# A change to a kernel

A Trainium2 kernel in raw Bass. Each change is traced through the code before it is run; then its result is given, and at the end why.

## The inputs

From the reference program:

~~~python
kernel_name = 'mk_adaln_ffn_d2_seqx_r8_970bf7'
~~~

The reference program's inputs, by name, type and shape:

~~~text
x: float32 [2, 512, 128]
cond_1024: float32 [2, 128]
itok_BxS_2_50255: int32 [2, 512]
L0_cond_weight: float32 [128, 128]
L0_ffn_w1: float32 [512, 128]
L0_ffn_conv_w: float32 [512, 1, 3]
L0_ffn_conv_b: float32 [512]
L0_ffn_w2: float32 [128, 512]
L1_cond_time_maa_k: float32 [128]
L1_cond_time_maa_r: float32 [128]
L1_cond_w_recept: float32 [128, 128]
L1_cond_w_key: float32 [16, 128, 256]
L1_cond_w_value: float32 [16, 256, 128]
L1_ffn_gamma_x: float32 [128]
L1_ffn_gamma_slot: float32 [128]
L1_ffn_slot_embeds: float32 [8, 64, 128]
L1_ffn_w1: float32 [128, 512]
L1_ffn_w2: float32 [512, 128]
~~~

## The kernel

This version passes the check below. Parts that the changes do not touch are left out, as marked.

~~~python
import concourse.bass as bass
from concourse import mybir
from contextlib import ExitStack
def adaln_ffn_depth2_kernel(
    nc: bass.Bass,
    x: bass.AP,
    cond: bass.AP,
    token_ids: bass.AP,
    l0_cond_w: bass.AP,
    l0_w1: bass.AP,
    l0_conv_w: bass.AP,
    l0_conv_b: bass.AP,
# ... lines 13 to 24 left out
):
# ... lines 26 to 31 left out
    X = mybir.AxisListType.X
    P = 128
    B, S, D = x.shape
    H = l0_w1.shape[0]
    E, _, F = w_key.shape
    NS = slot_embeds.shape[0] * slot_embeds.shape[1]
    F1 = l1_w1.shape[1]
    N = B * S
    C = max(4, N // E)
    T = N // P
    TB = S // P
    HC = H // P
    FC = F // P
    JS = NS // P
# ... lines 46 to 48 left out
    HALF = S
# ... lines 50 to 54 left out
    NL = B * (JS + TB)
    assert D == P and S == 512 and N == E * C and EPT == 2 and JS == 4 and TB == 4 and B == 2 and HC == 4
    MAGIC = 12582912.0
    NOWHERE = 4096.0
    IN_SCALE = float(D) ** -0.5
    HASH = 5099 % E
    ctx = ExitStack()
    with ctx:
        def sb(name, shape, dt=fp32):
            return ctx.enter_context(nc.sbuf_tensor(name, shape, dt))
        def sem(name):
            return ctx.enter_context(nc.semaphore(name))
        x_sb = sb("x_sb", [P, T, D])
        w0 = sb("w0", [P, D])
        w1_sb = sb("w1_sb", [P, HC, D])
        w2_sb = sb("w2_sb", [P, H])
# ... lines 71 to 80 left out
        wr = sb("wr", [P, D])
        wkey = sb("wkey", [P, E, F])
        wval = sb("wval", [P, E, FC, D])
        se = sb("se", [P, JS, D])
        v1 = sb("v1", [P, F1])
        v2 = sb("v2", [P, KF, D])
        ident = sb("ident", [P, P])
        ones = sb("ones", [P, P])
# ... lines 89 to 93 left out
        magic = sb("magic", [P, 2])
        neghalf = sb("neghalf", [P, TB])
        ys = sb("ys", [P, 2, B])
        w0sq = sb("w0sq", [P, D])
        dcol = sb("dcol", [P, 2, B])
        ddiag = sb("ddiag", [P, B, P])
        dvec = sb("dvec", [P, B, D])
        xTs = sb("xTs", [P, B, S])
        x1 = sb("x1", [P, T, D])
        xqf = sb("xqf", [P, T, D])
        xqh = sb("xqh", [P, B, S], fp32r)
        xql = sb("xql", [P, B, S], fp32r)
        stat = sb("stat", [P, 12, T])
        beta = sb("beta", [P, 8])
        w1t = sb("w1t", [P, HC, D])
        w2t = sb("w2t", [P, H])
        wq1T = sb("wq1T", [P, H], fp32r)
        wq2T = sb("wq2T", [P, HC, D], bf16)
        conv = sb("conv", [P, 2, S])
        g = sb("g", [P, B, HC, S])
        hr2 = sb("hr2", [P, 2, H])
        hq = sb("hq", [P, 2, HC, P], bf16)
        xn = sb("xn", [P, T, D])
# ... lines 117 to 119 left out
        onehot = sb("onehot", [P, T, E], bf16)
        picked = sb("picked", [P, T, E])
# ... lines 122 to 127 left out
        xT = sb("xT", [P, B, S + 1])
        xk = sb("xk", [P, 2, 2 * P])
        xr = sb("xr", [P, B, S])
        xkh = sb("xkh", [P, 2, P], fp32r)
        xkl = sb("xkl", [P, 2, P], fp32r)
        wrT = sb("wrT", [P, D])
# ... lines 134 to 138 left out
        gate = sb("gate", [P, B, S])
        dx = gate
        zraw = x1[:, :, :].rearrange("p t d -> p (t d)")
        zn = xqf
        zsq = xTs
        conv4 = [conv[:, 0, :], conv[:, 1, :], xTs[:, 0, :], xTs[:, 1, :]]
        zTh = xqh
        zTl = xql
        sen = w1t
        seT = w2t
        seTh = wq1T
        seTl = sb("seTl", [P, NS], fp32r)
        rowsum = sb("rowsum", [P, 3, NL])
        PR = NQ * QUAD * FC * C // S
        prob = hsq[:, :, :, :, :].rearrange("p q a c n -> p (q a c n)").rearrange("p (r n) -> p r n", r=PR)
        dispP = wkey[:, :, :].rearrange("p e f -> p (e f)").rearrange("p (b i n) -> p b i n", b=B, i=TB)
        combP = wval[:, :, :, :].rearrange("p e c d -> p (e c d)").rearrange("p (b j n) -> p b j n", b=B, j=JS)
        slotsT = gate
        hT = g
        proc = slotrow[:, :].rearrange("p (b j d) -> p b j d", b=B, j=JS)
# ... lines 159 to 162 left out
        def bank(k):
            return ps[:, 512 * k:512 * k + 512]
        x_in = [sem(f"x_in{b}") for b in range(B)]
        w0_in = sem("w0_in")
        w1_in = sem("w1_in")
        w2_in = sem("w2_in")
# ... lines 169 to 183 left out
        zTl_ready = sem("zTl_ready")
        zTh_ready = sem("zTh_ready")
# ... lines 186 to 195 left out
        wabs_ready = sem("wabs_ready")
        wsum_ready = sem("wsum_ready")
        beta_ready = sem("beta_ready")
        w1t_ready = sem("w1t_ready")
        w2t_ready = sem("w2t_ready")
        w1T_ready = sem("w1T_ready")
        w2T_ready = sem("w2T_ready")
        wq1_ready = sem("wq1_ready")
# ... lines 204 to 239 left out
        count_ready = sem("count_ready")
        route_ops = sem("route_ops")
# ... lines 242 to 248 left out
        sestat = sem("sestat")
        serms = sem("serms")
        sen_ready = sem("sen_ready")
# ... lines 252 to 258 left out
        hsq_ready = sem("hsq_ready")
        rlog_ready = sem("rlog_ready")
        gate_ready = sem("gate_ready")
        eo_ready = sem("eo_ready")
        eoh_ready = sem("eoh_ready")
# ... lines 264 to 269 stand in the diff
        zn_ready = sem("zn_ready")
        znT_ready = sem("znT_ready")
        zT_ready = sem("zT_ready")
        logit_ready = sem("logit_ready")
        max_ready = sem("max_ready")
# ... lines 275 to 281 left out
        slotsT_ready = sem("slotsT_ready")
# ... lines 283 to 295 left out
        TURNS = []
        for step in range(STEPS):
            if step < T:
                TURNS.append(("G", step))
            if 0 <= step - 2 < T:
# ... lines 301 to 310 stand in the diff
        def tail_bank(kind, n):
            return bank(RING[TURNS.index((kind, n))])
        def wait_tail_bank(pe, kind, n):
            at = TURNS.index((kind, n))
            earlier = [m for m in range(at) if RING[m] == RING[at]]
            if earlier:
                before, m = TURNS[earlier[-1]]
                pe.wait_ge(EMPTIED[before], m + 1)
        def mix_bank(t):
            return bank((4, 5, 7)[t % 3])[:, 0:D]
        def is_dispatch(u):
            return u % (JS + TB) < JS
        def n_dispatch(u):
            return JS * (u // (JS + TB)) + min(u % (JS + TB) + 1, JS)
        def n_combine(u):
            return u + 1 - n_dispatch(u)
        LAG = 3
        block = ctx.enter_context(nc.Block())
        @block.sync
        def _(sp):
# ... lines 331 to 333 left out
            sp.dma_start(w1_sb[:, :, :], l0_w1.rearrange("(c p) d -> p c d", p=P)).then_inc(w1_in, 16)
            sp.dma_start(w2_sb[:, :], l0_w2).then_inc(w2_in, 16)
# ... lines 336 to 339 left out
            sp.dma_start(se[:, :, :], slot_embeds.rearrange("e t d -> (e t) d").rearrange("(j p) d -> p j d", p=P))\
# ... lines 341 to 354 left out
        def _(pool):
            pool.memset(ones[:, :], 1.0).then_inc(const_ready, 1)
            pool.memset(ident[:, :], 0.0).then_inc(const_ready, 1)
            pool.memset(upper[:, :], 1.0).then_inc(const_ready, 1)
            pool.wait_ge(const_ready, 3)
            pool.affine_select(out=ident[:, :], in_=ident[:, :], compare_op=ALU.not_equal, fill=1.0,
# ... lines 361 to 366 left out
            pool.memset(magic[:, 0:1], MAGIC).then_inc(const_ready, 1)
            pool.memset(magic[:, 1:2], -MAGIC).then_inc(const_ready, 1)
            pool.memset(neghalf[:, :], -0.5).then_inc(const_ready, 1)
# ... lines 370 to 372 left out
                      allow_small_or_imprecise_dtypes=True).then_inc(const_ready, 1)
            pool.wait_ge(dcol_ready, 1)
            pool.wait_ge(const_ready, 10)
            pool.tensor_tensor(dcol[:, 1, :], dcol[:, 0, :], neghalf[:, 0:B], ALU.pow).then_inc(drms_ready, 1)
            pool.wait_ge(slot_ready, 1)
# ... lines 378 to 388 stand in the diff
                    pool.wait_ge(disp_added, j + 1)
                pool.tensor_scalar(permT[:, j, :], slotrow[:, :], slot_id[:, j:j + 1], None, ALU.is_equal)\
# ... lines 391 to 398 stand in the diff
        def _(act):
            act.dma_start(crows[:, :], cond).then_inc(cond_in, 16)
            act.dma_start(w0[:, :], l0_cond_w).then_inc(w0_in, 16)
            act.dma_start(ids[:, :], token_ids.rearrange("b (t p) -> (b t) p", p=P)).then_inc(ids_in, 16)
            act.wait_ge(const_ready, 1)
            act.activation(spare[:, 0:1], ones[:, 0:1], ACT.Silu).then_inc(table_in, 1)
            act.wait_ge(xT0_ready, 1)
            act.wait_ge(mod_ops, 2)
            act.activation(xTs[:, 0, :], bank(0), ACT.Copy, scale=ys[:, 0, 0:1]).then_inc(xTs_ready, 1)
            act.wait_ge(drow_ready, 1)
            act.activation(dvec[:, :, :].rearrange("p b d -> p (b d)"), bank(2)[:, 0:B * D], ACT.Copy)\
                .then_inc(dvec_ready, 1)
            act.wait_ge(const_ready, 9)
# ... lines 412 to 430 stand in the diff
                               bias=magic[:, 1:2]).then_inc(wq2_ready, 1)
            def slot_rows(half):
                act.wait_ge(row_ready, half + 1)
                act.activation(slotrow[:, HALF * half:HALF * half + HALF], bank(7), ACT.Copy)\
                    .then_inc(slotrow_ready, 1)
            def centre_tap(k):
# ... lines 437 to 443 left out
                act.activation(conv4[k % 4], h_bank(k), ACT.Identity, bias=cb[:, c:c + 1],
                               scale=cwb[:, c, 1:2]).then_inc(centre_ready, 1)
# ... lines 446 to 448 left out
            def round_hidden(t):
# ... lines 450 to 453 left out
                act.activation(hr2[:, t % 2, :], tail_bank("G", t), ACT.Identity, bias=magic[:, 0:1],
                               scale=stat[:, 5, t:t + 1]).then_inc(hround_ready, 1)
            def take_hidden(t):
# ... lines 457 to 459 left out
                act.activation(hq[:, t % 2, :, :], tail_bank("Q", t).rearrange("p (c n) -> p c n", c=HC),
                               ACT.Identity, bias=magic[:, 1:2]).then_inc(hq_ready, 1)
            def take_xT(q):
                b, o = q // 2, 2 * P * (q % 2)
                act.wait_ge(xnT_ready, q + 1)
                act.activation(xT[:, b, 1 + o:1 + o + 2 * P], tail_bank("N", q)[:, 0:2 * P], ACT.Copy).then_inc(xT_ready, 1)
            def take_xk_hi(t):
# ... lines 467 to 469 left out
                act.activation(xkh[:, t % 2, :], tail_bank("K", t)[:, 0:P], ACT.Copy).then_inc(xkh_ready, 1)
# ... lines 471 to 501 left out
            act.activation(dispT[:, 0:HALF], bank(0), ACT.Copy).then_inc(dispA_ready, 1)
            act.wait_ge(wrT_ready, 1)
            act.activation(wrT[:, :], bank(3)[:, 0:D], ACT.Copy).then_inc(wrTs_ready, 1)
# ... lines 505 to 511 left out
            act.activation(seT[:, :], bank(2), ACT.Copy, scale=beta[:, 3:4]).then_inc(seT_ready, 1)
            for b in range(B):
                act.wait_ge(rlog_ready, b + 1)
                act.activation(gate[:, b, :], bank(b), ACT.Sigmoid).then_inc(gate_ready, 1)
            act.activation(spare[:, 1:2], ones[:, 0:1], ACT.Exp).then_inc(table_in, 1)
            for hf in range(NH):
# ... lines 518 to 531 stand in the diff
            def exponent(u):
                act.wait_ge(max_ready, u + 1)
                if u >= PR:
                    act.wait_ge(probT_ready, u - PR + 1)
                act.activation(prob[:, u % PR, :], bank(u % 4), ACT.Exp, bias=rowsum[:, 0, u:u + 1],
                               accum_out=rowsum[:, 1, u:u + 1]).then_inc(exp_ready, 1)
            def take_dispP(u):
                b, j = u // (JS + TB), u % (JS + TB)
                act.wait_ge(probT_ready, u + 1)
                act.activation(dispP[:, b, :, P * j:P * j + P], bank(4 + u % 2).rearrange("p (i n) -> p i n", i=TB),
                               ACT.Copy).then_inc(dispP_ready, 1)
            for u in range(NL + LAG):
                if u == 3:
                    take_zn_hi(1)
                if u < NL:
                    exponent(u)
                if u >= LAG and is_dispatch(u - LAG):
                    take_dispP(u - LAG)
# ... lines 550 to 555 left out
        def _(dve):
# ... lines 557 to 559 left out
            dve.tensor_scalar(ys[:, 0, :], condT[:, :], IN_SCALE, None, ALU.mult).then_inc(mod_ops, 1)
            dve.wait_ge(mod_ops, 2)
            dve.tensor_tensor(ys[:, 1, :], ys[:, 0, :], ys[:, 0, :], ALU.mult).then_inc(mod_ops, 1)
            dve.wait_ge(w0_in, 16)
            dve.tensor_tensor(w0sq[:, :], w0[:, :], w0[:, :], ALU.mult).then_inc(mod_ops, 1)
# ... lines 565 to 567 left out
            dve.tensor_scalar(idi[:, 1, :], idi[:, 0, :], float(HASH), None, ALU.mult).then_inc(id_ops, 1)
            dve.wait_ge(dsum_ready, 1)
            dve.tensor_scalar(dcol[:, 0, :], bank(5)[:, 0:B], 1e-8, None, ALU.add).then_inc(dcol_ready, 1)
# ... lines 571 to 573 left out
            dve.tensor_scalar(xTs[:, 1, :], bank(1), ys[:, 0, 1:2], None, ALU.mult).then_inc(mod_ops, 1)
            dve.wait_ge(id_ops, 3)
            dve.tensor_copy(idf[:, :], idi[:, 2, :]).then_inc(id_ops, 1)
            dve.wait_ge(const_ready, 7)
            dve.wait_ge(drms_ready, 1)
# ... lines 579 to 596 stand in the diff
                dve.wait_ge(dvec_ready, 1)
                dve.tensor_tensor(x1[:, c, :], bank(3 + b).rearrange("p (t d) -> p t d", t=TB),
                                  dvec[:, b, :].unsqueeze(1).to_broadcast([P, TB, D]), ALU.mult)\
                    .then_inc(x1_ready, 1)
                dve.wait_ge(x1_ready, b + 1)
                dve.tensor_reduce(stat[:, 0, c], x1[:, c, :], X, ALU.max, apply_absolute_value=True)\
                    .then_inc(xstat, 1)
            def scale_of(b, part):
                c = slice(TB * b, TB * b + TB)
                if part == 0:
                    dve.wait_ge(xstat, 3 * b + 1)
                    dve.tensor_scalar(stat[:, 1, c], stat[:, 0, c], 1e-5, 1.0 / 127.0, ALU.max, ALU.mult)\
                        .then_inc(xstat, 1)
                else:
                    dve.wait_ge(xstat, 3 * b + 2)
                    dve.reciprocal(stat[:, 2, c], stat[:, 1, c]).then_inc(xstat, 1)
            def rescale(b):
                for t in range(TB * b, TB * b + TB):
                    if b == 0:
                        dve.wait_ge(xround, t + 1)
                    else:
                        dve.wait_ge(xround_act, t - TB + 1)
                    dve.tensor_scalar(xqf[:, t, :], xqf[:, t, :], MAGIC, stat[:, 1, t:t + 1],
                                      ALU.subtract, ALU.mult).then_inc(xq_ready, 1)
# ... lines 621 to 637 stand in the diff
                    .then_inc(xround, 1)
            rescale(0)
# ... lines 640 to 645 stand in the diff
            scale_of(1, 0)
            dve.wait_ge(route_ops, 2)
            dve.tensor_scalar(route[:, 1, :], route[:, 0, :], float(C), NOWHERE, ALU.is_gt, ALU.mult)\
                .then_inc(route_ops, 1)
# ... lines 650 to 669 stand in the diff
                dve.tensor_scalar(stat[:, 10, 0:JS], stat[:, 11, 0:JS], 1e-24, None, ALU.max).then_inc(sestat, 1)
            def columns():
                dve.wait_ge(vcols_ready, 1)
                dve.tensor_copy(xT[:, :, 0:1], condT[:, :].unsqueeze(2)).then_inc(edge_ready, 1)
                dve.tensor_scalar(beta[:, 2:3], gx[:, :], float(D) ** 0.5, None, ALU.mult).then_inc(gam_ready, 1)
                dve.tensor_scalar(beta[:, 3:4], gs[:, :], gx[:, :], float(D), ALU.mult, ALU.mult).then_inc(gam_ready, 1)
            def outer_tap(k, first):
                c, h, cv = k % HC, h_bank(k), conv4[k % 4]
                if first:
                    dve.wait_ge(centre_ready, k + 1)
                    dve.scalar_tensor_tensor(cv[:, 1:S], h[:, 0:S - 1], cwb[:, c, 0:1], cv[:, 1:S],
                                             ALU.mult, ALU.add).then_inc(taps_done, 1)
                else:
                    dve.wait_ge(taps_done, 2 * k + 1)
                    dve.scalar_tensor_tensor(cv[:, 0:S - 1], h[:, 1:S], cwb[:, c, 2:3], cv[:, 0:S - 1],
                                             ALU.mult, ALU.add).then_inc(taps_done, 1)
            def hidden_scale(t, part):
                if part == 0:
                    dve.wait_ge(gT_ready, t + 1)
                    dve.tensor_reduce(stat[:, 4, t:t + 1], tail_bank("G", t), X, ALU.max,
                                      apply_absolute_value=True).then_inc(hstat, 1)
                elif part == 1:
                    dve.wait_ge(hstat, 4 * t + 1)
                    dve.tensor_scalar(stat[:, 7, t:t + 1], stat[:, 4, t:t + 1], 1e-5, 1.0 / 127.0,
                                      ALU.max, ALU.mult).then_inc(hstat, 1)
                else:
                    dve.wait_ge(hstat, 4 * t + 2)
                    dve.reciprocal(stat[:, 5, t:t + 1], stat[:, 7, t:t + 1]).then_inc(hstat, 1)
                    dve.tensor_scalar(stat[:, 6, t:t + 1], stat[:, 7, t:t + 1], beta[:, 5:6], None, ALU.mult)\
                        .then_inc(hstat, 1)
            def residual(t):
                dve.wait_ge(o_ready, t + 1)
                dve.wait_ge(hstat, 4 * t + 4)
                dve.scalar_tensor_tensor(xn[:, t, :], tail_bank("O", t)[:, 0:D], stat[:, 6, t:t + 1], x_sb[:, t, :],
                                         ALU.mult, ALU.add).then_inc(xn_ready, 1)
            def token_shift(q):
# ... lines 706 to 710 left out
                dve.tensor_tensor(dx[:, b, o:o + 2 * P], xT[:, b, o:o + 2 * P], cur, ALU.subtract).then_inc(dx_ready, 1)
# ... lines 712 to 714 left out
                dve.scalar_tensor_tensor(xk[:, q % 2, :], dx[:, b, o:o + 2 * P], mk[:, :], cur, ALU.mult, ALU.add)\
                    .then_inc(xk_ready, 1)
            def gate_input(b):
                dve.scalar_tensor_tensor(xr[:, b, :], dx[:, b, :], mr[:, :], xT[:, b, 1:S + 1], ALU.mult, ALU.add)\
                    .then_inc(xr_ready, 1)
            def take_xk_lo(t):
                dve.wait_ge(xkh_ready, t + 1)
                dve.tensor_tensor(xkl[:, t % 2, :], tail_bank("K", t)[:, 0:P], xkh[:, t % 2, :], ALU.subtract)\
                    .then_inc(xkl_ready, 1)
            def outer_taps(k):
# ... lines 725 to 743 stand in the diff
                    hidden_scale(s, 0)
                    hidden_scale(s, 1)
                if 0 <= s - 2 < T:
                    residual(s - 2)
                if s < T:
                    hidden_scale(s, 2)
                if 0 <= s - 5 < T:
                    take_xk_lo(s - 5)
                if k < NCH:
                    outer_taps(k)
# ... lines 754 to 759 stand in the diff
                gate_input(b)
            for q in range(NQ):
                dve.wait_ge(hrel_ready, q + 1)
                dve.tensor_tensor(hsq[:, q, :, :, :].rearrange("p a c n -> p (a c n)"), hrel[:, q % 2, :],
                                  bank(4 + q), ALU.mult).then_inc(hsq_ready, 1)
# ... lines 765 to 767 left out
            dve.tensor_tensor(seTl[:, :], seT[:, :], seTh[:, :], ALU.subtract).then_inc(seT_halves, 1)
            for hf in range(NH):
                dve.wait_ge(eoh_ready, hf + 1)
                hs = slice(HALF * hf, HALF * hf + HALF)
                dve.tensor_tensor(eol[:, hs], bank(2 + hf), eoh[:, hs], ALU.subtract).then_inc(eol_ready, 1)
            def gated(b):
# ... lines 774 to 794 stand in the diff
                if u == 4:
                    take_zn_lo(1)
                if u < NL:
                    dve.wait_ge(logit_ready, u + 1)
                    dve.tensor_reduce(rowsum[:, 0, u:u + 1], bank(u % 4), X, ALU.max, negate=True)\
                        .then_inc(max_ready, 1)
                if 2 <= u < NL + 2:
                    v = u - 2
                    dve.wait_ge(exp_ready, v + 1)
                    dve.reciprocal(rowsum[:, 2, v:v + 1], rowsum[:, 1, v:v + 1]).then_inc(den_ready, 1)
                    if is_dispatch(v):
                        dve.wait_ge(den_ready, v + 1)
                        dve.tensor_scalar(prob[:, v % PR, :], prob[:, v % PR, :], rowsum[:, 2, v:v + 1], None,
                                          ALU.mult).then_inc(prob_ready, 1)
                v = u - LAG
                if v >= 0 and not is_dispatch(v):
                    b, i = v // (JS + TB), v % (JS + TB) - JS
# ... lines 812 to 818 stand in the diff
                dve.wait_ge(down_ready, b + 1)
                dve.tensor_copy(proc[:, b, :, :], bank(6).rearrange("p (j d) -> p j d", j=JS)).then_inc(proc_ready, 1)
                for i in range(TB):
                    t = TB * b + i
                    u = (JS + TB) * b + JS + i
                    dve.wait_ge(mix_ready, t + 1)
                    dve.wait_ge(den_ready, u + 1)
                    dve.scalar_tensor_tensor(res[:, t, :], mix_bank(t), rowsum[:, 2, u:u + 1],
                                             xn[:, t, :], ALU.mult, ALU.add).then_inc(res_ready, 1)
        @block.tensor
        def _(pe):
            mm = nc.tensor.matmul
            turn = nc.tensor.transpose
            pe.wait_ge(const_ready, 6)
            pe.wait_ge(cond_in, 16)
            turn(bank(6)[:, 0:B], crows[:, :], ident[0:B, 0:B]).then_inc(condT_ready, 1)
            for b in range(B):
                pe.wait_ge(x_in[b], 16)
                for i in range(TB):
                    last = turn(bank(b)[:, P * i:P * i + P], x_sb[:, TB * b + i, :], ident[:, :])
                last.then_inc(xT0_ready, 1)
            pe.wait_ge(mod_ops, 4)
            mm(bank(5)[:, 0:B], w0sq[:, :], ys[:, 1, :], start=True, stop=True).then_inc(dsum_ready, 1)
            def modulated(b):
# ... lines 843 to 846 left out
                for i in range(TB):
                    last = mm(bank(3 + b)[:, D * i:D * i + D], xTs[:, b, P * i:P * i + P], w0[:, :],
                              start=True, stop=True)
                last.then_inc(modl_ready, 1)
            modulated(0)
            pe.wait_ge(id_ops, 4)
            turn(bank(7)[:, 0:T], idf[:, :], ident[0:T, 0:T]).then_inc(ecolT_ready, 1)
# ... lines 854 to 862 stand in the diff
            mm(cnt, upper[:, :], oh, start=True, stop=False)
            for k in range(1, T):
                last = mm(cnt[:, E * k:T * E], onesb[:, :], oh[:, 0:(T - k) * E], start=False, stop=(k == T - 1))
            last.then_inc(count_ready, 1)
            def turn_xq(b):
                pe.wait_ge(xq_ready, TB * (b + 1))
                for i in range(TB):
                    last = turn(bank((0, 4)[b])[:, P * i:P * i + P], xqf[:, TB * b + i, :], ident[:, :])
                last.then_inc(xqT_ready, 1)
            turn_xq(0)
            pe.wait_ge(w1t_ready, 2)
# ... lines 874 to 879 stand in the diff
            def turn_w2():
                pe.wait_ge(w2t_ready, 2)
                for c in range(HC):
                    last = turn(bank(6)[:, P * c:P * c + P], w2t[:, P * c:P * c + P], ident[:, :])
                last.then_inc(w2T_ready, 1)
            def slot_rows(half):
# ... lines 886 to 890 left out
                mm(bank(7), ones[:, :], diag[:, TB * half:TB * half + TB, :].rearrange("p t n -> p (t n)"),
                   start=True, stop=True).then_inc(row_ready, 1)
            def hidden(k):
                b, c = k // HC, k % HC
                if k == 0:
                    pe.wait_ge(wq1_ready, 1)
# ... lines 897 to 901 left out
                mm(h_bank(k), wq1T[:, P * c:P * c + P], xqh[:, b, :], start=True, stop=False)
                mm(h_bank(k), wq1T[:, P * c:P * c + P], xql[:, b, :], start=False, stop=True)\
                    .then_inc(h_ready, 1)
            def turn_g(t):
                b, i = t // TB, t % TB
                pe.wait_ge(g_ready, HC * (b + 1))
                if t == 0:
                    pe.wait_ge(slotrow_ready, NH)
                    pe.wait_ge(vcols_ready, 1)
                wait_tail_bank(pe, "G", t)
                for c in range(HC):
                    last = turn(tail_bank("G", t)[:, P * c:P * c + P], g[:, b, c, P * i:P * i + P], ident[:, :])
                last.then_inc(gT_ready, 1)
            def turn_hq(t):
                pe.wait_ge(hround_ready, t + 1)
                wait_tail_bank(pe, "Q", t)
                for c in range(HC):
                    last = turn(tail_bank("Q", t)[:, P * c:P * c + P], hr2[:, t % 2, P * c:P * c + P],
                                ident[:, :])
                last.then_inc(hqT_ready, 1)
            def down0(t):
# ... lines 923 to 926 left out
                for c in range(HC):
                    last = mm(tail_bank("O", t)[:, 0:D], hq[:, t % 2, c, :], wq2T[:, c, :], start=(c == 0), stop=(c == HC - 1))
                last.then_inc(o_ready, 1)
            def turn_xn(q):
                pe.wait_ge(xn_ready, 2 * (q + 1))
                wait_tail_bank(pe, "N", q)
                for i in range(2):
                    last = turn(tail_bank("N", q)[:, P * i:P * (1 + i)], xn[:, 2 * q + i, :], ident[:, :])
                last.then_inc(xnT_ready, 1)
            def turn_xk(t):
                pe.wait_ge(xk_ready, t // 2 + 1)
                wait_tail_bank(pe, "K", t)
                turn(tail_bank("K", t)[:, 0:P], xk[:, (t // 2) % 2, P * (t % 2):P * (t % 2) + P], ident[:, :])\
                    .then_inc(xkT_ready, 1)
            def dispatch(t):
                pe.wait_ge(perm_ready, t + 1)
                pe.wait_ge(xkl_ready, t + 1)
                for half in range(NH):
                    pm = one_hot(t)[:, HALF * half:HALF * half + HALF]
                    mm(bank(half), xkh[:, t % 2, :], pm, start=(t == 0), stop=False)
                for half in range(NH):
                    pm = one_hot(t)[:, HALF * half:HALF * half + HALF]
                    last = mm(bank(half), xkl[:, t % 2, :], pm, start=False, stop=(t == T - 1))
# ... lines 950 to 980 stand in the diff
            last.then_inc(senT_ready, 1)
            pe.wait_ge(wr_in, 16)
            turn(bank(3)[:, 0:D], wr[:, :], ident[:, :]).then_inc(wrT_ready, 1)
            pe.wait_ge(key_in, 16)
            pe.wait_ge(hq_ready, T)
            for q in range(NQ):
# ... lines 987 to 990 left out
                for a in range(QUAD):
                    e = QUAD * q + a
                    for c in range(FC):
                        o = (FC * a + c) * C
                        last = mm(bank(4 + q)[:, o:o + C], wkey[:, e, P * c:P * c + P], dispT[:, C * e:C * e + C],
# ... lines 996 to 1000 left out
            for b in range(B):
                mm(bank(b), wrT[:, :], xr[:, b, :], start=True, stop=True).then_inc(rlog_ready, 1)
            pe.wait_ge(val_in, 16)
            pe.wait_ge(seT_ready, 1)
            for j in range(J):
                for a in range(EPT):
                    e = EPT * j + a
                    pe.wait_ge(hsq_ready, e // QUAD + 1)
                    eo = bank(2 + j // TB)[C * a:C * a + C, D * (j % TB):D * (j % TB) + D]
                    for c in range(FC):
                        last = mm(eo, hsq[:, e // QUAD, e % QUAD, c, :], wval[:, e, c, :],
# ... lines 1012 to 1015 left out
            pe.wait_ge(hsq_ready, NQ)
            def turn_zraw(b):
                pe.wait_ge(z_ready, b + 1)
                for i in range(TB):
# ... lines 1020 to 1042 stand in the diff
                if is_dispatch(u):
                    o = P * k
                    (wh, wl), (mh, ml) = (seTh[:, o:o + P], seTl[:, o:o + P]), (zTh[:, b, :], zTl[:, b, :])
                else:
# ... lines 1047 to 1054 stand in the diff
                    pe.wait_ge(prob_ready, n_dispatch(u))
                if u >= 2:
                    if is_dispatch(u - 2):
                        pe.wait_ge(dispP_ready, n_dispatch(u - 2))
                    else:
                        pe.wait_ge(combP_ready, n_combine(u - 2))
                for i in range(4):
                    last = turn(bank(4 + u % 2)[:, P * i:P * i + P], prob[:, u % PR, P * i:P * i + P], ident[:, :])
                last.then_inc(probT_ready, 1)
# ... lines 1064 to 1074 stand in the diff
                pe.wait_ge(slotsT_ready, b + 1)
                for k in range(KF):
                    n = KF * b + k
                    if n >= 4:
                        pe.wait_ge(hT_ready, n - 3)
                    mm(bank(n % 4), v1[:, P * k:P * k + P], slotsT[:, b, :], start=True, stop=True)\
                        .then_inc(up_ready, 1)
            def down1(b):
                pe.wait_ge(hT_ready, KF * (b + 1))
                if b == 0:
                    pe.wait_ge(slotsT_ready, B)
                else:
                    pe.wait_ge(proc_ready, b)
                for j in range(JS):
                    for k in range(KF):
                        last = mm(bank(6)[:, D * j:D * j + D], hT[:, b, k, P * j:P * j + P], v2[:, k, :],
                                  start=(k == 0), stop=(k == KF - 1))
                last.then_inc(down_ready, 1)
            def combine(b):
                pe.wait_ge(proc_ready, b + 1)
                pe.wait_ge(combP_ready, TB * (b + 1))
                for i in range(TB):
                    t = TB * b + i
                    if t >= 3:
                        pe.wait_ge(res_ready, t - 2)
                    for j in range(JS):
# ... lines 1101 to 1108 stand in the diff
                    logits(u)
                if u >= LAG:
                    turn_prob(u - LAG)
                if u == 2:
# ... lines 1113 to 1121 stand in the diff
            down1(1)
            combine(1)
_INS = ['x', 'cond_1024', 'itok_BxS_2_50255', 'L0_cond_weight', 'L0_ffn_w1', 'L0_ffn_conv_w', 'L0_ffn_conv_b',
        'L0_ffn_w2', 'L1_cond_time_maa_k', 'L1_cond_time_maa_r', 'L1_cond_w_recept', 'L1_cond_w_key',
        'L1_cond_w_value', 'L1_ffn_gamma_x', 'L1_ffn_gamma_slot', 'L1_ffn_slot_embeds', 'L1_ffn_w1', 'L1_ffn_w2']
_OUTS = [((2, 512, 128), 'float32')]
def kernel(**inputs):
# ... lines 1129 to 1134 left out
    for name in _INS:
        a = _np.ascontiguousarray(inputs[name])
        arrays[f"in_{name}_dram"] = a
        args.append(nc.dram_tensor(f"in_{name}_dram", a.shape, _mybir.dt.from_np(a.dtype), kind="ExternalInput").ap())
    for i, (shape, dtype) in enumerate(_OUTS):
        dt = _mybir.dt.from_np(_np.dtype(dtype))
        args.append(nc.dram_tensor(f"out_{i}_dram", shape, dt, kind="ExternalOutput").ap())
# ... lines 1142 to 1145 left out
~~~

## The check

Each version is built for the chip and then run in the instruction-level simulator with its race detector on. The run must end, and the outputs must be finite and agree with the reference within bounds. A version can fail by a data race, a semaphore race, a deadlock, NaN or inf, wrong values, a read of memory that it has not written, or a refusal by the build. The simulator fills memory that was never written with NaN and refuses most reads of bytes that still belong to an earlier tile.

## Change 1, to the kernel above

~~~diff
--- before.py
+++ after.py
@@ -264,6 +264,7 @@
         eol_ready = sem("eol_ready")
         y_ready = sem("y_ready")
         z_ready = sem("z_ready")
+        zsq_ready = sem("zsq_ready")
         zsum_ready = sem("zsum_ready")
         zclip_ready = sem("zclip_ready")
         zrms_ready = sem("zrms_ready")
@@ -301,10 +302,12 @@
                 TURNS.append(("O", step - 2))
             if 0 <= step - 1 < T:
                 TURNS.append(("Q", step - 1))
-            if 0 <= step - 5 < T:
+            if 0 <= step - 5 < T and step % 2 == 0:
                 TURNS.append(("K", step - 5))
             if lag_of_pair(step) is not None:
                 TURNS.append(("N", lag_of_pair(step)))
+            if 0 <= step - 5 < T and step % 2 == 1:
+                TURNS.append(("K", step - 5))
         EMPTIED = {"G": hround_ready, "Q": hq_ready, "O": xn_ready, "N": xT_ready, "K": xkl_ready}
         FOUR = TURNS.index(("G", 4))
         RING = [4 + n % 4 if n < FOUR else (2, 3, 4, 5, 6, 7)[(n - FOUR) % 6] for n in range(len(TURNS))]
@@ -378,11 +381,11 @@
             pool.wait_ge(const_ready, NCONST)
             pool.tensor_tensor(diag[:, :, :], ident[:, :].unsqueeze(1).to_broadcast([P, T, P]),
                                route[:, 3, :].unsqueeze(2).to_broadcast([P, T, P]), ALU.mult).then_inc(diag_ready, 1)
-            pool.wait_ge(sestat, 2)
-            pool.tensor_tensor(rowsum[:, 2, 0:JS], stat[:, 10, 0:JS], neghalf[:, 0:JS], ALU.pow).then_inc(serms, 1)
             for t in range(T):
                 pool.tensor_scalar(one_hot(t), iota_s[:, :], route[:, 3, t:t + 1], None, ALU.is_equal)\
                     .then_inc(perm_ready, 1)
+            pool.wait_ge(sestat, 2)
+            pool.tensor_tensor(rowsum[:, 2, 0:JS], stat[:, 10, 0:JS], neghalf[:, 0:JS], ALU.pow).then_inc(serms, 1)
             pool.wait_ge(slotrow_ready, NH)
             for j in range(J):
                 if j >= NP:
@@ -391,8 +394,6 @@
                     .then_inc(permT_ready, 1)
             for b in range(B):
                 c = slice(TB * b, TB * b + TB)
-                pool.wait_ge(zsum_ready, TB * (b + 1))
-                pool.tensor_scalar(stat[:, 8, c], stat[:, 0, c], 1e-24, None, ALU.max).then_inc(zclip_ready, 1)
                 pool.wait_ge(zclip_ready, b + 1)
                 pool.tensor_tensor(stat[:, 9, c], stat[:, 8, c], neghalf[:, :], ALU.pow).then_inc(zrms_ready, 1)
         @block.scalar
@@ -412,19 +413,17 @@
             act.wait_ge(beta_ready, 2)
             act.activation(w1t[:, :, :].rearrange("p c d -> p (c d)"), w1_sb[:, :, :].rearrange("p c d -> p (c d)"),
                            ACT.Identity, bias=magic[:, 0:1], scale=beta[:, 6:7]).then_inc(w1t_ready, 1)
-            act.wait_ge(w2_in, 16)
-            act.activation(w2t[:, :], w2_sb[:, :], ACT.Identity, bias=magic[:, 0:1], scale=beta[:, 7:8])\
-                .then_inc(w2t_ready, 1)
             def take_xq_hi(b):
                 act.wait_ge(xqT_ready, b + 1)
                 act.activation(xqh[:, b, :], bank((0, 4)[b]), ACT.Copy).then_inc(xqh_ready, 1)
-            act.wait_ge(w1T_ready, 1)
-            act.activation(wq1T[:, :], bank(5), ACT.Identity, bias=magic[:, 1:2]).then_inc(wq1_ready, 1)
             take_xq_hi(0)
             for t in range(TB, T):
                 act.wait_ge(xstat, 6)
                 act.activation(xqf[:, t, :], x1[:, t, :], ACT.Identity, bias=magic[:, 0:1],
                                scale=stat[:, 2, t:t + 1]).then_inc(xround_act, 1)
+            act.wait_ge(beta_ready, 4)
+            act.activation(w2t[:, :], w2_sb[:, :], ACT.Identity, bias=magic[:, 0:1], scale=beta[:, 7:8])\
+                .then_inc(w2t_ready, 1)
             def take_w2():
                 act.wait_ge(w2T_ready, 1)
                 act.activation(wq2T[:, :, :], bank(6).rearrange("p (c d) -> p c d", c=HC), ACT.Identity,
@@ -518,14 +517,11 @@
                 act.wait_ge(eo_ready, hf + 1)
                 act.activation(eoh[:, HALF * hf:HALF * hf + HALF], bank(2 + hf), ACT.Copy).then_inc(eoh_ready, 1)
             def z_squares(b):
-                act.wait_ge(zT_ready, b + 1)
-                for i in range(TB):
-                    t = TB * b + i
-                    act.activation(zsq[:, b, P * i:P * i + P], bank(6 + b)[:, P * i:P * i + P], ACT.Square,
-                                   accum_out=stat[:, 0, t:t + 1]).then_inc(zsum_ready, 1)
+                act.wait_ge(z_ready, b + 1)
+                act.activation(zsq[:, b, :], zraw[:, S * b:S * b + S], ACT.Square).then_inc(zsq_ready, 1)
             def take_zn_hi(b):
                 act.wait_ge(znT_ready, b + 1)
-                act.activation(zTh[:, b, :], bank(6 + b), ACT.Copy).then_inc(zTh_ready, 1)
+                act.activation(zTh[:, b, :], bank((3, 7)[b]), ACT.Copy).then_inc(zTh_ready, 1)
             z_squares(0)
             take_zn_hi(0)
             z_squares(1)
@@ -579,18 +575,15 @@
             for b in range(B):
                 dve.tensor_scalar(ddiag[:, b, :], ident[:, :], dcol[:, 1, b:b + 1], None, ALU.mult)\
                     .then_inc(ddiag_ready, 1)
+            dve.wait_ge(w1_in, 16)
+            dve.tensor_reduce(beta[:, 0:1], w1_sb[:, :, :].rearrange("p c d -> p (c d)"), X, ALU.add,
+                              apply_absolute_value=True).then_inc(wabs_ready, 1)
             dve.wait_ge(ecolT_ready, 1)
             dve.tensor_copy(ecol[:, :], bank(7)[:, 0:T]).then_inc(ecol_ready, 1)
             dve.wait_ge(ecol_ready, 1)
             dve.tensor_tensor(onehot[:, :, :], ecol[:, :].unsqueeze(2).to_broadcast([P, T, E]),
                               iota_e[:, :].unsqueeze(1).to_broadcast([P, T, E]), ALU.is_equal)\
                 .then_inc(onehot_ready, 1)
-            dve.wait_ge(w1_in, 16)
-            dve.tensor_reduce(beta[:, 0:1], w1_sb[:, :, :].rearrange("p c d -> p (c d)"), X, ALU.add,
-                              apply_absolute_value=True).then_inc(wabs_ready, 1)
-            dve.wait_ge(w2_in, 16)
-            dve.tensor_reduce(beta[:, 1:2], w2_sb[:, :], X, ALU.add, apply_absolute_value=True)\
-                .then_inc(wabs_ready, 1)
             def demodulate(b):
                 c = slice(TB * b, TB * b + TB)
                 dve.wait_ge(modl_ready, b + 1)
@@ -621,17 +614,16 @@
             def take_xq_lo(b):
                 dve.wait_ge(xqh_ready, b + 1)
                 dve.tensor_tensor(xql[:, b, :], bank((0, 4)[b]), xqh[:, b, :], ALU.subtract).then_inc(xql_ready, 1)
+            def weight_scale(n):
+                dve.wait_ge(wsum_ready, n + 1)
+                dve.tensor_scalar(beta[:, 4 + n:5 + n], bank(6)[:, 0:1], 1.0 / (H * D), 1e-5, ALU.mult, ALU.max)\
+                    .then_inc(beta_ready, 1)
+                dve.wait_ge(beta_ready, 2 * n + 1)
+                dve.reciprocal(beta[:, 6 + n:7 + n], beta[:, 4 + n:5 + n]).then_inc(beta_ready, 1)
             demodulate(0)
-            dve.wait_ge(wsum_ready, 1)
-            dve.tensor_scalar(beta[:, 4:6], bank(6)[:, 0:2], 1.0 / (H * D), 1e-5, ALU.mult, ALU.max)\
-                .then_inc(beta_ready, 1)
+            weight_scale(0)
             scale_of(0, 0)
-            dve.wait_ge(beta_ready, 1)
-            dve.reciprocal(beta[:, 6:8], beta[:, 4:6]).then_inc(beta_ready, 1)
             scale_of(0, 1)
-            dve.wait_ge(count_ready, 1)
-            dve.tensor_tensor(picked[:, :, :], bank(7)[:, P:2 * P].rearrange("p (t e) -> p t e", t=T),
-                              onehot[:, :, :], ALU.mult).then_inc(route_ops, 1)
             dve.wait_ge(xstat, 3)
             for t in range(TB):
                 dve.tensor_scalar(xqf[:, t, :], x1[:, t, :], stat[:, 2, t:t + 1], MAGIC, ALU.mult, ALU.add)\
@@ -640,6 +632,15 @@
             dve.wait_ge(w1t_ready, 1)
             w1tf = w1t[:, :, :].rearrange("p c d -> p (c d)")
             dve.tensor_scalar(w1tf, w1tf, MAGIC + 1.0, MAGIC - 1.0, ALU.min, ALU.max).then_inc(w1t_ready, 1)
+            dve.wait_ge(w2_in, 16)
+            dve.tensor_reduce(beta[:, 1:2], w2_sb[:, :], X, ALU.add, apply_absolute_value=True)\
+                .then_inc(wabs_ready, 1)
+            dve.wait_ge(w1T_ready, 1)
+            dve.tensor_scalar(wq1T[:, :], bank(5), MAGIC, None, ALU.subtract).then_inc(wq1_ready, 1)
+            take_xq_lo(0)
+            dve.wait_ge(count_ready, 1)
+            dve.tensor_tensor(picked[:, :, :], bank(7)[:, P:2 * P].rearrange("p (t e) -> p t e", t=T),
+                              onehot[:, :, :], ALU.mult).then_inc(route_ops, 1)
             demodulate(1)
             dve.wait_ge(route_ops, 1)
             dve.tensor_reduce(route[:, 0, :], picked[:, :, :], X, ALU.add).then_inc(route_ops, 1)
@@ -650,20 +651,19 @@
             scale_of(1, 1)
             dve.scalar_tensor_tensor(route[:, 2, :], ecol[:, :], float(C), route[:, 0, :], ALU.mult, ALU.add)\
                 .then_inc(route_ops, 1)
-            take_xq_lo(0)
+            weight_scale(1)
             dve.wait_ge(route_ops, 4)
             dve.scalar_tensor_tensor(route[:, 3, :], route[:, 1, :], -1.0, route[:, 2, :], ALU.add, ALU.add)\
                 .then_inc(slot_ready, 1)
-            dve.wait_ge(w2t_ready, 1)
-            dve.tensor_scalar(w2t[:, :], w2t[:, :], MAGIC + 1.0, MAGIC - 1.0, ALU.min, ALU.max).then_inc(w2t_ready, 1)
             dve.wait_ge(conv_in, 16)
             dve.tensor_scalar(cwb[:, :, :], cw[:, :, :], beta[:, 4:5], None, ALU.mult).then_inc(cwb_ready, 1)
             dve.wait_ge(vecT_ready, 1)
             dve.tensor_copy(vcols[:, :], bank(7)[:, 2 * P:2 * P + HC + 4]).then_inc(vcols_ready, 1)
             def slot_norms():
                 dve.wait_ge(se_in, 16)
+                dve.wait_ge(w1T_ready, 1)
                 for j in range(JS):
-                    sq = dve.scalar_tensor_tensor(xn[:, j, :], se[:, j, :], 1.0, se[:, j, :], ALU.mult, ALU.mult,
+                    sq = dve.scalar_tensor_tensor(sen[:, j, :], se[:, j, :], 1.0, se[:, j, :], ALU.mult, ALU.mult,
                                                   accum_out=stat[:, 11, j:j + 1])
                 sq.then_inc(sestat, 1)
                 dve.wait_ge(sestat, 1)
@@ -725,19 +725,15 @@
                 outer_tap(k, True)
                 outer_tap(k, False)
             outer_taps(0)
+            dve.wait_ge(w2t_ready, 1)
+            dve.tensor_scalar(w2t[:, :], w2t[:, :], MAGIC + 1.0, MAGIC - 1.0, ALU.min, ALU.max).then_inc(w2t_ready, 1)
             rescale(1)
             outer_taps(1)
-            slot_norms()
+            take_xq_lo(1)
             outer_taps(2)
-            take_xq_lo(1)
             outer_taps(3)
             columns()
             outer_taps(4)
-            dve.wait_ge(serms, 1)
-            dve.wait_ge(w1T_ready, 1)
-            for j in range(JS):
-                dve.tensor_scalar(sen[:, j, :], se[:, j, :], rowsum[:, 2, j:j + 1], None, ALU.mult)\
-                    .then_inc(sen_ready, 1)
             for s in range(STEPS):
                 k = HC + 1 + s
                 if s < T:
@@ -754,6 +750,13 @@
                 q = lag_of_pair(s)
                 if q is not None:
                     token_shift(q)
+                if s == 3:
+                    slot_norms()
+                if s == T + 1:
+                    dve.wait_ge(serms, 1)
+                    for j in range(JS):
+                        dve.tensor_scalar(sen[:, j, :], se[:, j, :], rowsum[:, 2, j:j + 1], None, ALU.mult)\
+                            .then_inc(sen_ready, 1)
             dve.wait_ge(disp_added, T)
             dve.tensor_copy(dispT[:, HALF:N], bank(1)).then_inc(dispV_ready, 1)
             for b in range(B):
@@ -774,21 +777,28 @@
                 dve.wait_ge(y_ready, b + 1)
                 dve.wait_ge(gate_ready, b + 1)
                 dve.tensor_tensor(zraw[:, S * b:S * b + S], bank(4 + b), gate[:, b, :], ALU.mult).then_inc(z_ready, 1)
+            def clip_norm(b):
+                dve.wait_ge(zsum_ready, b + 1)
+                dve.tensor_scalar(stat[:, 8, TB * b:TB * b + TB], bank(4 + b)[:, 0:TB], 1e-24, None, ALU.max)\
+                    .then_inc(zclip_ready, 1)
             def normalise(b):
+                dve.wait_ge(zT_ready, b + 1)
                 dve.wait_ge(zrms_ready, b + 1)
                 for t in range(TB * b, TB * b + TB):
                     dve.tensor_scalar(zn[:, t, :], bank(6 + b)[:, P * (t % TB):P * (t % TB) + P],
                                       stat[:, 9, t:t + 1], None, ALU.mult).then_inc(zn_ready, 1)
             def take_zn_lo(b):
                 dve.wait_ge(zTh_ready, b + 1)
-                dve.tensor_tensor(zTl[:, b, :], bank(6 + b), zTh[:, b, :], ALU.subtract).then_inc(zTl_ready, 1)
+                dve.tensor_tensor(zTl[:, b, :], bank((3, 7)[b]), zTh[:, b, :], ALU.subtract).then_inc(zTl_ready, 1)
             gated(0)
+            clip_norm(0)
+            gated(1)
             normalise(0)
-            gated(1)
+            clip_norm(1)
             take_zn_lo(0)
             def take_slots(b):
                 dve.wait_ge(slots_ready, b + 1)
-                dve.tensor_scalar(slotsT[:, b, :], bank(6), beta[:, 2:3], None, ALU.mult).then_inc(slotsT_ready, 1)
+                dve.tensor_scalar(slotsT[:, b, :], bank(6 + b), beta[:, 2:3], None, ALU.mult).then_inc(slotsT_ready, 1)
             for u in range(NL + LAG):
                 if u == 2:
                     normalise(1)
@@ -812,7 +822,7 @@
                     dve.wait_ge(probT_ready, v + 1)
                     dve.tensor_copy(combP[:, b, :, P * i:P * i + P],
                                     bank(4 + v % 2).rearrange("p (j n) -> p j n", j=JS)).then_inc(combP_ready, 1)
-                if u == 2 * (JS + TB) - 1:
+                if u == 2 * (JS + TB) - 2:
                     take_slots(0)
             take_slots(1)
             for b in range(B):
@@ -854,9 +864,13 @@
             pe.wait_ge(ddiag_ready, B)
             mm(bank(2)[:, 0:B * D], ones[:, :], ddiag[:, :, :].rearrange("p b n -> p (b n)"),
                start=True, stop=True).then_inc(drow_ready, 1)
+            def weight_sum(n):
+                pe.wait_ge(wabs_ready, n + 1)
+                if n:
+                    pe.wait_ge(beta_ready, n)
+                mm(bank(6)[:, 0:1], ones[:, :], beta[:, n:n + 1], start=True, stop=True).then_inc(wsum_ready, 1)
+            weight_sum(0)
             modulated(1)
-            pe.wait_ge(wabs_ready, 2)
-            mm(bank(6)[:, 0:2], ones[:, :], beta[:, 0:2], start=True, stop=True).then_inc(wsum_ready, 1)
             pe.wait_ge(onehot_ready, 1)
             cnt = bank(7)[:, P:2 * P]
             oh = onehot[:, :, :].rearrange("p t e -> p (t e)")
@@ -874,6 +888,7 @@
             for c in range(HC):
                 last = turn(bank(5)[:, P * c:P * c + P], w1t[:, c, :], ident[:, :])
             last.then_inc(w1T_ready, 1)
+            weight_sum(1)
             pe.wait_ge(vec_in, 16 * 5)
             pe.wait_ge(route_ops, 1)
             turn(bank(7)[:, 2 * P:2 * P + HC + 4], vrows[:, :], ident[0:HC + 4, 0:HC + 4]).then_inc(vecT_ready, 1)
@@ -950,31 +965,34 @@
                 last.then_inc(disp_added, 1)
             hidden(0)
             hidden(1)
-            turn_w2()
             hidden(2)
             hidden(3)
+            turn_w2()
             turn_xq(1)
             slot_rows(0)
             hidden(4)
             slot_rows(1)
+            turn_g(0)
             hidden(5)
             hidden(6)
             for s in range(STEPS):
                 if HC + 3 + s < NCH:
                     hidden(HC + 3 + s)
-                if s < T:
+                if 1 <= s < T:
                     turn_g(s)
                 if 0 <= s - 2 < T:
                     down0(s - 2)
                 if 0 <= s - 1 < T:
                     turn_hq(s - 1)
-                if 0 <= s - 5 < T:
+                if 0 <= s - 5 < T and s % 2 == 0:
                     turn_xk(s - 5)
                 q = lag_of_pair(s)
                 if q is not None:
                     turn_xn(q)
                 if 0 <= s - 6 < T:
                     dispatch(s - 6)
+                if 0 <= s - 5 < T and s % 2 == 1:
+                    turn_xk(s - 5)
             pe.wait_ge(sen_ready, JS)
             for j in range(JS):
                 last = turn(bank(2)[:, P * j:P * j + P], sen[:, j, :], ident[:, :])
@@ -1020,23 +1038,30 @@
                     o = S * b + P * i
                     last = turn(bank(6 + b)[:, P * i:P * i + P], zraw[:, o:o + P], ident[:, :])
                 last.then_inc(zT_ready, 1)
+            def z_sums(b):
+                pe.wait_ge(zsq_ready, b + 1)
+                for i in range(TB):
+                    last = mm(bank(4 + b)[:, i:i + 1], zsq[:, b, P * i:P * i + P], ones[:, 0:1], start=True, stop=True)
+                last.then_inc(zsum_ready, 1)
             for b in range(B):
                 for j in range(J):
                     pe.wait_ge(eol_ready, j // TB + 1)
                     w = permT[:, j, S * b:S * b + S]
                     mm(bank(4 + b), eoh[:, D * j:D * j + D], w, start=(j == 0), stop=False)
                     last = mm(bank(4 + b), eol[:, D * j:D * j + D], w, start=False, stop=(j == J - 1))
+                    if b == 1 and j == 1:
+                        turn_zraw(0)
                     if b == 1 and j == 2:
-                        turn_zraw(0)
+                        z_sums(0)
                 last.then_inc(y_ready, 1)
             def turn_z(b):
-                pe.wait_ge(zn_ready, TB * (b + 1))
                 for i in range(TB):
-                    last = turn(bank(6 + b)[:, P * i:P * i + P], zn[:, TB * b + i, :], ident[:, :])
+                    pe.wait_ge(zn_ready, TB * b + i + 1 if b == 0 else TB * (b + 1))
+                    last = turn(bank((3, 7)[b])[:, P * i:P * i + P], zn[:, TB * b + i, :], ident[:, :])
                 last.then_inc(znT_ready, 1)
             def logits(u):
                 b, k = u // (JS + TB), u % (JS + TB)
-                pe.wait_ge(zTl_ready, b + 1)
+                pe.wait_ge(zTh_ready, b + 1)
                 pe.wait_ge(seT_halves, 2)
                 if u >= 4:
                     pe.wait_ge(exp_ready, u - 3)
@@ -1047,8 +1072,13 @@
                     o = P * (k - JS)
                     (wh, wl), (mh, ml) = (zTh[:, b, o:o + P], zTl[:, b, o:o + P]), (seTh[:, :], seTl[:, :])
                 mm(bank(u % 4), wh, mh, start=True, stop=False)
-                mm(bank(u % 4), wh, ml, start=False, stop=False)
-                mm(bank(u % 4), wl, mh, start=False, stop=True).then_inc(logit_ready, 1)
+                if is_dispatch(u):
+                    mm(bank(u % 4), wl, mh, start=False, stop=False)
+                    pe.wait_ge(zTl_ready, b + 1)
+                    mm(bank(u % 4), wh, ml, start=False, stop=True).then_inc(logit_ready, 1)
+                else:
+                    mm(bank(u % 4), wh, ml, start=False, stop=False)
+                    mm(bank(u % 4), wl, mh, start=False, stop=True).then_inc(logit_ready, 1)
             def turn_prob(u):
                 pe.wait_ge(exp_ready, u + 1)
                 if is_dispatch(u):
@@ -1064,11 +1094,8 @@
             def slots(b, i):
                 if i == 0:
                     pe.wait_ge(dispP_ready, JS * (b + 1))
-                    if b == 0:
-                        pe.wait_ge(zTl_ready, B)
-                    else:
-                        pe.wait_ge(slotsT_ready, b)
-                last = mm(bank(6), zn[:, TB * b + i, :], dispP[:, b, i, :], start=(i == 0), stop=(i == TB - 1))
+                    pe.wait_ge(zn_ready if b == 0 else zTl_ready, (T, B)[b])
+                last = mm(bank(6 + b), zn[:, TB * b + i, :], dispP[:, b, i, :], start=(i == 0), stop=(i == TB - 1))
                 if i == TB - 1:
                     last.then_inc(slots_ready, 1)
             def up1(b):
@@ -1101,8 +1128,9 @@
                         last = mm(mix_bank(t), combP[:, b, j, P * i:P * i + P], proc[:, b, j, :],
                                   start=(j == 0), stop=(j == JS - 1))
                     last.then_inc(mix_ready, 1)
+            z_sums(1)
+            turn_zraw(1)
             turn_z(0)
-            turn_zraw(1)
             pe.wait_ge(v_in, 32)
             for u in range(NL + LAG):
                 if u < NL:
@@ -1113,9 +1141,9 @@
                     turn_z(1)
                 if JS + TB < u <= JS + TB + TB:
                     slots(0, u - JS - TB - 1)
+                if u >= NL + LAG - TB:
+                    slots(1, u - (NL + LAG - TB))
             up1(0)
-            for i in range(TB):
-                slots(1, i)
             up1(1)
             down1(0)
             combine(0)
~~~

### Trace

1. The hunks in order:
   - New semaphore `zsq_ready`.
   - TURNS: K moves behind N at odd steps.
   - Pool: `serms` moves behind `one_hot`; the clip into `stat[:, 8]` goes.
   - Act: the w2t rounding moves later behind `beta_ready` 4; the wq1T write goes.
   - Act: `z_squares` reads zraw; `take_zn_hi` reads bank 3 or 7.
   - DVE: the w1 sum moves up and the w2 sum moves down.
   - DVE: `weight_scale(n)`, wq1T on DVE, picked and `take_xq_lo(0)` moved.
   - DVE: `slot_norms` uses sen as scratch; the w2t clamp, `take_xq_lo(1)` and the sen scaling move.
   - DVE tail: `clip_norm`, new banks for zn and slots, `take_slots(0)` one turn earlier.
   - PE: `weight_sum(n)`, `turn_w2` and `turn_g(0)` moved, odd `turn_xk` after dispatch.
   - PE tail: `z_sums`, split logits, slots in bank 6+b, new order after the y loop.

2. Weight scales. Can `beta_ready` stall? PE `weight_sum(0)` waits `wabs_ready` 1, set by the moved w1 reduction. `weight_scale(0)` raises `beta_ready` to 1, then 2; Act's w1t waits 2. DVE clamps w1t, reduces w2 (`wabs_ready` 2), then waits `w1T_ready` 1. PE gives that before `weight_sum(1)`, which needs `wabs_ready` 2 and `beta_ready` 1. `weight_scale(1)` then gives 3 and 4, releasing Act's w2t. Bank 6 column 0 is rewritten only after `pe.wait_ge(beta_ready, n)`, hence after DVE read it. The dropped `act.wait_ge(w2_in, 16)` is covered: `beta_ready` 4 follows DVE's own `dve.wait_ge(w2_in, 16)`.

3. wq1T on DVE: bank 5 in PSUM to an fp32r SBUF tile, one PSUM input, behind `w1T_ready` 1. The values are -1, 0 or 1. PE waits `wq1_ready` 1 in `hidden(0)`. Legal and ordered.

4. `slot_norms` writes sen, which is w1t. Is w1t still needed? Its last readers are the four transposes ending in `w1T_ready`, and `dve.wait_ge(w1T_ready, 1)` stands in front. The scaling at s = 9 waits `serms` 1, which follows the `sestat` chain. Pool now waits `sestat` 2 after all T `one_hot` writes, so dispatch does not hang on it.

5. `turn_w2` and `turn_g(0)`. The clamp now follows `outer_taps(0)`, and `turn_g(0)` stands before `hidden(5)`. Whether Act's order of centre taps, `take_w2` and silu suits this lies in omitted lines 471 to 501; this stays undecided and carries no weight. Bank 6 itself is safe: w2T waits on w2t, which follows the scale read.

6. TURNS. At odd s, PE runs G, O, Q, K, matching the list. In the steady state K(s-5) takes the bank six turns back, that of Q(s-2), guarded by `hq_ready`. Act can give that no later than DVE's token shift of the same pair runs. No cycle appears here.

7. `z_sums` geometry. zraw is [D, tokens]; `mm(bank(4 + b)[:, i:i + 1], zsq[:, b, P * i:P * i + P], ones[:, 0:1], ...)` gives [128, 1] sums over D, one column per i. The four columns are disjoint and nothing accumulates, so each start clearing the bank's bits does no harm, as the Trainium skill's PSUM page describes `first_mm`. Bank 4 is rewritten after `z_ready` 1 and `zsq_ready` 1, so after DVE's `gated(0)` read it. The open group sits in bank 5.

8. First trip of the z chain. PE finishes b = 0: `y_ready` 1. DVE `gated(0)`: `z_ready` 1. PE at b = 1, j = 1 runs `turn_zraw(0)`. Act `z_squares(0)` waits `z_ready` 1 and gives `zsq_ready` 1. At j = 2 PE runs `z_sums(0)`, giving `zsum_ready` 1. The loop ends with `y_ready` 2. DVE `clip_norm(0)` gives `zclip_ready` 1, and Pool gives `zrms_ready` 1. DVE `gated(1)` gives `z_ready` 2; `normalise(0)` gives `zn_ready` 4. All of this proceeds.

9. Second trip. After the loop PE runs `z_sums(1)`, `turn_zraw(1)`, `turn_z(0)`, in that order. `z_sums(1)` begins with `pe.wait_ge(zsq_ready, b + 1)`, so it needs 2. Who raises it? Only `z_squares(b)`, once per call. Act's calls are the unchanged context `z_squares(0)`, `take_zn_hi(0)`, `z_squares(1)`. Act must pass `take_zn_hi(0)` first, whose `act.wait_ge(znT_ready, b + 1)` needs 1.

10. Who raises `znT_ready`? Only `turn_z`, at `last.then_inc(znT_ready, 1)`. Is there an earlier `turn_z(0)`? The y loop calls only `turn_zraw(0)` and `z_sums(0)`; `turn_z(1)` stands at u == 2, later still. So `turn_z(0)` is behind `z_sums(1)` on PE. Before the change PE ran `turn_z(0)` first and then `turn_zraw(1)`, and Act's order matched that. Now PE waits for `zsq_ready` 2 from Act, and Act waits for `znT_ready` 1 from PE.

11. Could an unseen line break the ring? Act's hunk covers old lines 518 to 531 in full, ending at `z_squares(1)`, and `zsq_ready` is a new name appearing only in changed lines. Each engine passes its own waits in program order. DVE cannot help: it runs on to `clip_norm(1)`, which waits `zsum_ready` 2, and Pool waits `zclip_ready` 2. The cycle holds on every schedule.

12. Remaining places. The split logits wait `zTh_ready`, then `zTl_ready` before the zTl read in the dispatch form. In the combine form zTl is a stationary operand; its `zTl_ready` value was already awaited by the same b's dispatch turns. Slots in bank 6 and 7 wait on `zn_ready` T or `zTl_ready` B; bank 7's zn readers are done by then.

13. Weighing: no printed line gives a race or wrong value ahead of the z chain. The cycle of steps 9 to 11 is certain and comes before the first logits. The forecast is a deadlock: PE at `z_sums(1)`, Act at `take_zn_hi(0)`, DVE at `clip_norm(1)`.

Verdict before the run: it deadlocks (chance of passing: 2 in 100).

### Result

The version deadlocked.

~~~text
DeadlockException: Deadlock detected!
simulate(): machine quiescent with 54 timeline(s) still parked — deadlock:
  core 0 I-123: parked on SemWait { wait: SyncWait { sync_type: semaphore, id: 205, ant_name: Some("zclip_ready"), wait_mode: sem_ge_imm, wait_value: Some(2), wait_reg: None }, receive_overhead_ns: 35 }
  core 0 I-1326: parked on SemWait { wait: SyncWait { sync_type: semaphore, id: 203, ant_name: Some("zsq_ready"), wait_mode: sem_ge_imm, wait_value: Some(2), wait_reg: None }, receive_overhead_ns: 29 }
  core 0 I-308: parked on SemWait { wait: SyncWait { sync_type: semaphore, id: 208, ant_name: Some("znT_ready"), wait_mode: sem_ge_imm, wait_value: Some(1), wait_reg: None }, receive_overhead_ns: 8 }
~~~

## Trying a fix

Steps 9 to 11 found this ring: I-1326 is PE in `z_sums(1)` on `zsq_ready` 2, I-308 Act in `take_zn_hi(0)` on `znT_ready` 1, and I-123 Pool on `zclip_ready` 2. The repair is to give `zsq_ready` 2 before Act waits for `znT_ready`.

~~~diff
--- before.py
+++ after.py
@@ -524,6 +524,6 @@
                 act.activation(zTh[:, b, :], bank((3, 7)[b]), ACT.Copy).then_inc(zTh_ready, 1)
             z_squares(0)
+            z_squares(1)
             take_zn_hi(0)
-            z_squares(1)
             def exponent(u):
                 act.wait_ge(max_ready, u + 1)
~~~

`z_squares(1)` needs only `z_ready` 2, which `gated(1)` gives after `clip_norm(0)`, so `z_sums(1)` and `turn_z(0)` can run and release `take_zn_hi(0)`. The squares write the other half of `zsq`. The risk is a fault hidden in the later tail: bank 3 passes to `logits(3)` only after `zTl_ready` 1, and bank 7 passes to `slots(1, 0)` after `zTl_ready` 2. Both handovers look ordered, so a pass is likely. Chance of passing: 90 in 100.

The patched version passed the check.

The run confirms that the swap clears the deadlock and that the check finds no second fault in the tail; the patched version was not run on a chip. The patch cures the fault. It keeps all of the change and gives up no overlap, because `turn_z(0)` already stands behind `z_sums(1)` on PE, which needs `z_squares(1)`. PE's order is another place to mend: `turn_z(0)` needs only `zn_ready` up to 4, which `normalise(0)` gives without `z_sums(1)`, so putting it in front of `z_sums(1)` would also open the ring. That was not run. Pool's I-123 is not part of the ring, though the try lists it there: Pool waits for DVE's `clip_norm(1)`, which waits for `z_sums(1)`, and neither `z_sums(1)` nor `take_zn_hi(0)` waits for Pool's batch 1 step. No run tested the other hunks alone.

## Why change 1 failed

The rule comes from the code: each engine passes its waits in program order, so a wait cannot depend on an increment behind itself. Before the change both engines took batch 0's step first: PE ran `turn_z(0)` before `turn_zraw(1)`, as Act ran `take_zn_hi(0)` before `z_squares(1)`. A chip would hang too (not run); the Trainium skill's page on debugging hangs lists unsatisfiable semaphore waits as a cause.

The trace in hindsight. The forecast was right. Steps 9 and 10 decided it, and they hold; step 11 also foresaw Pool's wait.

Step 5 left the order of Act's omitted lines open. The patched version keeps that part unchanged and passes, and the failing run had already reached the z chain, so no hang lies there. Step 6 relied on the omitted `lag_of_pair` and on partly omitted lines of `token_shift` for its bank turns; in the patched version's run the check found no fault in them.

To carry over. When a change adds or moves a cross-engine step, write the order of calls on the engines involved side by side and check that no wait stands before an increment on which, through the other engines, that same wait depends. A wait for batch 1 may stand before batch 0's increment, as `z_sums(1)` before `turn_z(0)` still does in the patched version, if the other engine can satisfy it without that increment.
